# A change to a kernel

A Trainium2 kernel in raw Bass. Each change is traced through the code before it is run; then its result is given, and at the end why.

## The inputs

From the reference program:

~~~python
kernel_name = 'mk_decoder_preln_d1_seqx_r4_4fdc66'
~~~

The reference program's inputs, by name, type and shape:

~~~text
x: float32 [16, 256, 256]
ctx_1024: float32 [16, 77, 256]
L0_attn_W: float32 [256, 768]
L0_xattn_Wq: float32 [256, 256]
L0_xattn_bq: float32 [256]
L0_xattn_Wk: float32 [256, 256]
L0_xattn_bk: float32 [256]
L0_xattn_Wv: float32 [256, 256]
L0_xattn_bv: float32 [256]
L0_ffn_Wfc_s: float32 [256, 1024]
L0_ffn_bfc_s: float32 [1024]
L0_ffn_Wproj_s: float32 [1024, 256]
L0_ffn_bproj_s: float32 [256]
L0_ffn_Wr: float32 [256, 8]
L0_ffn_Wfc: float32 [8, 256, 1024]
L0_ffn_bfc: float32 [8, 1024]
L0_ffn_Wproj: float32 [8, 1024, 256]
L0_ffn_bproj: float32 [8, 256]
~~~

## The kernel

This version passes the check below. Parts that the changes do not touch are left out, as marked.

~~~python
from contextlib import ExitStack
import concourse.bass as bass
from concourse import mybir
F32 = mybir.dt.float32
F16 = mybir.dt.float16
I32 = mybir.dt.int32
U32 = mybir.dt.uint32
ALU = mybir.AluOpType
ACT = mybir.ActivationFunctionType
AX = mybir.AxisListType
ds = bass.ds
P = 128
LN_EPS = 1e-5
ATTN_EPS = 1e-6
W_SCALE = 256.0
A_SCALE = 16.0
UNSCALE = 1.0 / (W_SCALE * A_SCALE)
LAG = 4
def decoder_layer(nc, x, ctx_in, attn_w, wq_in, bq_in, wk_in, bk_in, wv_in, bv_in,
                  fc_s, bfc_s, proj_s, bproj_s, wr_in, fc, bfc, proj, bproj, out):
    B, S, D = x.shape
    CK = ctx_in.shape[1]
    E, _, H = fc.shape
    T = B * S
    TB = S // P
    TILES = T // P
    DK = D // P
    FC = H // P
    BLK = S
    NSH = T // BLK
    NRT = 2 * T // BLK + E - 1
    NBLK = NSH + NRT
    ROW = D + E + 1
    HALVES = 2 * (E + 1)
    SCALE = float(D) ** -0.5
    assert S == 256 and D == 256 and H == 1024 and CK <= P
    rows_dram = nc.dram_tensor("rows_by_expert", [NRT * BLK, ROW], F32).ap()
    x2_dram = nc.dram_tensor("x2_residual", [T, D], F32).ap()
    def tiles_of(ap, b):
        return ap.rearrange("(b t p) n -> b p t n", t=TB, p=P)[ds(b, 1)].rearrange("b p t n -> p (b t) n")
    out_rows = out.rearrange("b s d -> (b s) d")
    x_rows = x.rearrange("b s d -> (b s) d")
    with ExitStack() as stack:
        def sb(name, shape, dt):
            return stack.enter_context(nc.sbuf_tensor(name, shape, dt))
        def pb(name, shape, dt=F32):
            return stack.enter_context(nc.psum_tensor(name, shape, dt))
        def sem(name):
            return stack.enter_context(nc.semaphore(name))
        w1 = sb("w1_parts", [P, HALVES * 2048], F16)
        w2 = sb("w2_parts", [P, HALVES * 2048], F16)
        rows = sb("rows", [P, TILES, ROW], F32)
        rows16 = rows[:, :, :].bitcast(F16)
# ... lines 54 to 65 left out
        mv = sb("mean_var", [P, 3, TB, 2], F32)
# ... lines 67 to 69 left out
        rstd = sb("rstd", [P, 3 * TB], F32)
        nmax = sb("nmax", [P, TB], F32)
        nbias = sb("nbias", [P, TB], F32)
        psum_p = sb("p_sum", [P, TB], F32)
# ... lines 74 to 76 left out
        lg = sb("logits", [P, TB, E], F32)
        max8 = sb("max8", [P, TB, 8], F32)
        max8_at = sb("max8_at", [P, TB, 8], U32)
        top = sb("top_values", [P, TILES, 2], F32)
        top_f = sb("top_experts", [P, TILES, 2], F32)
        dest = sb("dest_rows", [P, 2, TILES], I32)
        blk_expert = sb("block_expert", [P, NRT], I32)
        FW = ROW * TB + 512 + 1024 + 512 + 1024 + 512 + 256
        fbuf = sb("expert_buffers", [P, FW], F32)
        at = [0]
        def cut(n):
            at[0] += n
            return fbuf[:, at[0] - n:at[0]]
# ... lines 90 to 102 left out
        def lend(n, pattern=None, **dims):
            for r in regions:
                if r[2] - r[1] >= n:
                    r[1] += n
                    ap = r[0][:, r[1] - n:r[1]]
                    return ap.rearrange(pattern, **dims) if pattern else ap
            raise ValueError("no room")
# ... lines 110 to 113 left out
        xn = [lend(TB * D, "p (t n) -> p t n", t=TB) for _ in range(3)]
        xnT = [lend(DK * S, "p (k n) -> p k n", k=DK) for _ in range(3)]
        expk = lend(TB * D, "p (t n) -> p t n", t=TB)
        expq = lend(DK * S, "p (k n) -> p k n", k=DK)
        kfeat = lend(TB * D, "p (t n) -> p t n", t=TB)
        qfeatT = lend(DK * S, "p (k n) -> p k n", k=DK)
        q2T = lend(DK * S, "p (k n) -> p k n", k=DK)
# ... lines 121 to 124 left out
        k2T = lend(DK * CK, "p (k n) -> p k n", k=DK)
        v2 = lend(D)
        bv = lend(D)
        prob = lend(TB * CK, "p (t n) -> p t n", t=TB)
# ... lines 129 to 133 left out
        def scratch(n):
            route[0][1] += n
            return tail2[:, route[0][1] - n:route[0][1]]
        TE = TILES * E
        def te(ap):
            return ap.rearrange("p (t e) -> p t e", e=E)
# ... lines 140 to 167 left out
        bank_kv = pb("bank_kv", [P, 2, 512])
# ... lines 169 to 173 left out
        qps = bank3[:, :].rearrange("p (k n) -> p k n", k=DK)
# ... lines 175 to 177 left out
        v2_ps = bank7[:, 0:D]
        sc_ps = bank7[:, 0:TB * CK].rearrange("p (t n) -> p t n", t=TB)
        pT_ps = bank7[:, 0:S]
        pv_ps = bank_kv[:, 0, :].rearrange("p (t n) -> p t n", t=TB)
        lg_ps = bank_kv[:, 1, 0:TB * E].rearrange("p (t n) -> p t n", t=TB)
# ... lines 183 to 186 left out
        s = {}
        for name in ("const_loaded x_loaded ctx_loaded w1_loaded w2_loaded x2_stored pads_stored "
                     "ident16_set ones_set ident_set pow_set biasT_done bias_ready "
                     "stats_part var_ready rstd_ready xn1_ready xn2_ready xn3_ready "
                     "t1_done t2_done t3_done t1_copied t2_copied t3_copied "
                     "kv_done q_done expk_ready v_copied expq_ready kmin kfeat_ready qmin qfeat_ready "
                     "state_done state_copied attn_done z_step x1_ready "
                     "ctxT_done ctxT_copied k2v2_done k2_ready v2_ready q2_done q2_ready "
                     "scores_done smax_step smax_ready p_ready rinv_ready pT_done pT_copied pv_done x2_ready "
# ... lines 196 to 201 left out
        def live(b):
            return not isinstance(b, int) or 0 <= b < B
        def got(eng, name, b):
            eng.wait_ge(s[name], b + 1)
        def got_if(eng, name, b):
            if isinstance(b, int):
                b = min(b, B - 1)
                if b < 0:
                    return
            eng.wait_ge(s[name], b + 1)
        def apart(eng):
            eng.wait_ge(s["const_loaded"], 10 * 16)
        def steps(eng, step, ahead=1):
            for i in range(-1, LAG + 1):
                step(i)
            with eng.Fori(LAG + 1, B - ahead) as i:
                step(i)
            for i in range(B - ahead, B + LAG):
                step(i)
        def half_of(i):
            if isinstance(i, int) and not LAG <= i < B:
                return 2 * E + i if i in (0, 1) else None
            return i - LAG
        def part_count(i):
            if isinstance(i, int) and not LAG <= i < B:
                return min(max(i, 0), 2)
            return i - (LAG - 2)
# ... lines 229 to 242 left out
        def is_last(G):
            return isinstance(G, int) and G == NBLK - 1
        def next_kind(G, routed):
            if is_last(G):
                return None
            return "routed" if routed or (isinstance(G, int) and G == NSH - 1) else "shared"
        @block.sync
        def _(sp):
            def load(dst, src):
                sp.dma_start(dst, src).then_inc(s["const_loaded"], 16)
# ... lines 253 to 267 left out
            def load_half(half, before):
                shared = isinstance(half, int) and half >= 2 * E
                a = w1_shared[half - 2 * E] if shared else w1_half[ds(half, 1)].rearrange("a p f -> p (a f)")
                c = w2_shared[half - 2 * E] if shared else w2_half[ds(half, 1)].rearrange("a p c n -> p (a c) n")
                sp.wait_ge(s["w_lo"], before)
                sp.dma_start(stage1[:, :], a).then_inc(s["w1_loaded"], 16)
                sp.dma_start(stage2[:, :, :], c).then_inc(s["w2_loaded"], 16)
            def step(i):
                if (half := half_of(i)) is not None:
                    load_half(half, part_count(i))
                b = i + 2
                if (isinstance(b, int) and 1 <= b < B) or not isinstance(b, int):
                    sp.wait_ge(s["x_loaded"], b * 16)
                    sp.dma_start(rows[:, ds(b * TB, TB), 0:D], tiles_of(x_rows, b)).then_inc(s["x_loaded"], 16)
                if live(i - 1):
                    b = i - 1
                    sp.wait_ge(s["ctxT_done"], b)
                    sp.dma_start(ctx_sb[0:CK, :], ctx_in[ds(b, 1)].rearrange("b s d -> s (b d)"))\
                        .then_inc(s["ctx_loaded"], 16)
                if live(i - 3):
                    b = i - 3
                    got(sp, "x2_ready", b)
                    sp.wait_ge(s["x2_stored"], b * 16)
                    sp.dma_start(tiles_of(x2_dram, b), rows[:, ds(b * TB, TB), 0:D])\
                        .then_inc(s["x2_stored"], 16)
            steps(sp, step, ahead=2)
            sp.wait_ge(s["logits_done"], B)
            sp.wait_ge(s["pads_stored"], 16)
            def load_b2(G, e):
                sp.wait_ge(s["y_read"], G)
                src = bproj_s.rearrange("(a n) -> a n", a=1) if isinstance(e, int) else bproj[ds(e, 1)]
                sp.dma_start(b2blk, src.broadcast_to([P, D])).then_inc(s["b2_loaded"], 16)
            def finish_shared(G):
                got(sp, "y_ready", G)
                sp.dma_start(tiles_of(out_rows, G), ybuf).then_inc(s["y_stored"], 16)
            def shared_block(G):
                if isinstance(G, int) and G == 0:
                    sp.wait_ge(s["x2_stored"], B * 16)
                else:
                    sp.wait_ge(s["y_ready"], G)
                sp.dma_start(x2blk, tiles_of(x2_dram, G)).then_inc(s["x2blk_loaded"], 16)
                load_b2(G, E)
                if not (isinstance(G, int) and G == 0):
                    finish_shared(G - 1)
            def last_halves(k):
                for q in range(k, k + 2):
                    load_half(2 * E - 4 + q, B - LAG + 2 + q)
# ... lines 315 to 323 left out
            def load_rows(n):
                sp.wait_ge(s["meta_taken"], n)
                sp.dma_start(xrow, tiles_of(rows_dram, n)).then_inc(s["xrow_loaded"], 16)
            def expert_of(n):
                return sp.value_load(blk_expert[0:1, ds(n, 1)], min_val=0, max_val=E - 1)
# ... lines 329 to 337 left out
        def _(pool):
# ... lines 339 to 353 left out
            pool.tensor_copy(ident16[:, :], ident[:, :]).then_inc(s["ident16_set"], 1)
            def step(k):
                pool.wait_ge(s["var_ready"], k + 1)
                pool.tensor_tensor(rstd[:, :], var_eps[:, :], minus_half[:, :], ALU.pow).then_inc(s["rstd_ready"], 1)
            with pool.Fori(0, B + LAG) as k:
                step(k)
            pool.wait_ge(s["logits_done"], B)
            pool.wait_ge(s["xf_ready"], B)
            pool.iota(iota_i, [[0, TILES], [1, E]], base=0, channel_multiplier=0).then_inc(s["route_iota"], 1)
            pool.iota(iota_blk_i, [[1, NRT]], base=0, channel_multiplier=0).then_inc(s["route_iota"], 1)
# ... lines 364 to 398 left out
        def _(act):
            def copy(dst, src, name):
                act.activation(dst, src, ACT.Copy).then_inc(s[name], 1)
            def convert_hi(half, before):
                act.wait_ge(s["w1_loaded"], (before + 1) * 16)
                act.wait_ge(s["w2_loaded"], (before + 1) * 16)
                act.activation(w1[:, ds(half * 2048, 1024)], stage1[:, :], ACT.Copy, scale=W_SCALE)
                act.activation(w2[:, ds(half * 2048, 1024)], stage2[:, :, :].rearrange("p c n -> p (c n)"),
                               ACT.Copy, scale=W_SCALE).then_inc(s["w_hi"], 1)
            def step(i):
                if live(i - 3):
                    b = i - 3
                    got(act, "smax_ready", b)
                    got_if(act, "pT_done", b - 1)
                    for t in range(TB):
                        op = act.activation(prob[:, t, :], sc_ps[:, t, :], ACT.Exp, bias=nbias[:, t:t + 1],
                                            scale=SCALE, accum_out=psum_p[:, t:t + 1])
                    op.then_inc(s["p_ready"], 1)
                if live(i):
                    got(act, "t1_done", i)
                    copy(xnT[0], tr, "t1_copied")
                if live(i - 1):
                    got(act, "state_done", i - 1)
                    copy(state, bank_st[:, :, 0:D + 1], "state_copied")
                if live(i):
                    got(act, "kv_done", i)
                    got_if(act, "kfeat_ready", i - 1)
                    act.activation(expk, bank_kv[:, :, 0:D], ACT.Exp).then_inc(s["expk_ready"], 1)
                    copy(vones[:, :, 0:D], bank_kv[:, :, D:2 * D], "v_copied")
                    got(act, "q_done", i)
                    got_if(act, "qfeat_ready", i - 1)
                    act.activation(expq, qps, ACT.Exp).then_inc(s["expq_ready"], 1)
                if live(i - 3):
                    got(act, "pT_done", i - 3)
                    got_if(act, "pv_done", i - 4)
                    copy(probT[0:CK, :], pT_ps[0:CK, :], "pT_copied")
                if live(i - 2):
                    got(act, "t2_done", i - 2)
                    copy(xnT[1], tr, "t2_copied")
                    got(act, "ctxT_done", i - 2)
                    copy(ctxT, ctxT_ps, "ctxT_copied")
                if live(i - 4):
                    got(act, "t3_done", i - 4)
                    copy(xnT[2], tr, "t3_copied")
                if live(i - 2):
                    got(act, "k2v2_done", i - 2)
                    for m in range(DK):
                        op = act.activation(k2T[:, m, :], k2T_ps[:, m, :], ACT.Identity, bias=bk[:, m:m + 1])
                    op.then_inc(s["k2_ready"], 1)
                    got(act, "q2_done", i - 2)
                    for m in range(DK):
                        op = act.activation(q2T[:, m, :], q2ps[:, m, :], ACT.Identity, bias=bq[:, m:m + 1])
                    op.then_inc(s["q2_ready"], 1)
                if (half := half_of(i)) is not None:
                    convert_hi(half, part_count(i))
            act.wait_ge(s["biasT_done"], 1)
            copy(bias_cols[:, :], q2ps.rearrange("p k n -> p (k n)")[:, 0:NB1 + 2 * DK], "bias_ready")
            act.wait_ge(s["bias_ready"], 1)
            steps(act, step)
            act.wait_ge(s["route_step"], 1)
            act.activation(edlog, dlog, ACT.Exp).then_inc(s["exp_gate"], 1)
            def body(G, parity, routed, before):
                e = E
                if routed:
                    e = act.value_load(blk_expert[0:1, ds(G - NSH, 1)], min_val=0, max_val=E - 1)
                for f in range(FC):
                    got(act, "up_done", FC * G + f)
                    if not (isinstance(G, int) and FC * G + f < 2):
                        act.wait_ge(s["g_ready"], FC * G + (f - 1))
                    bias = bias_cols[:, ds(e * FC + f, 1)]
                    act.activation(g32[f % 2], hid[f % 2][:, 0:BLK], ACT.Gelu_apprx_tanh, bias=bias,
                                   scale=UNSCALE).then_inc(s["gelu_done"], 1)
                    if f == 5 and not is_last(G):
                        got(act, "rowT_done", G + 1)
                        copy(xT[1 - parity].rearrange("p k l n -> p (k l n)"), rowT_ps, "xT_ready")
                    if isinstance(G, int) and G in (0, NSH - 1) and f in (2, 6):
                        q = 2 * (G > 0) + (f == 6)
                        act.wait_ge(s["routed"], 1)
                        convert_hi(2 * E - 4 + q, B - LAG + 2 + q)
# ... lines 478 to 482 left out
        def _(dve):
            route_count = [0]
            def chain(op, name, count, own=False):
                op.then_inc(s[name], 1)
                if own:
                    apart(dve)
                dve.wait_ge(s[name], count)
            def convert_lo(half, before):
                dve.wait_ge(s["w_hi"], before + 1)
                for w, stage in ((w1, stage1[:, :]), (w2, stage2[:, :, :].rearrange("p c n -> p (c n)"))):
                    op = dve.scalar_tensor_tensor(w[:, ds(half * 2048 + 1024, 1024)], stage, W_SCALE,
                                                  w[:, ds(half * 2048, 1024)], ALU.mult, ALU.subtract)
                op.then_inc(s["w_lo"], 1)
            def step(i):
                if live(i - 3):
                    b = i - 3
                    got(dve, "scores_done", b)
                    got_if(dve, "p_ready", b - 1)
                    chain(dve.reduce_max(nmax[:, :], sc_ps, AX.X, negate=True), "smax_step", b + 1)
                    dve.tensor_scalar(nbias[:, :], nmax[:, :], SCALE, None, ALU.mult).then_inc(s["smax_ready"], 1)
                if live(i):
                    got(dve, "expk_ready", i)
                    chain(dve.tensor_scalar(expk, expk, 1.0, None, ALU.min), "kmin", i + 1)
                    got(dve, "v_copied", i)
                    got_if(dve, "state_done", i - 1)
                    dve.scalar_tensor_tensor(kfeat, bank_kv[:, :, 0:D], 1.0, expk, ALU.add, ALU.max)\
                        .then_inc(s["kfeat_ready"], 1)
                if live(i - 3):
                    got(dve, "p_ready", i - 3)
                    dve.reciprocal(rinv[:, :], psum_p[:, :]).then_inc(s["rinv_ready"], 1)
                if live(i - 1):
# ... lines 514 to 518 left out
                    for t in range(TB):
                        r = rows[:, ds(b * TB + t, 1), 0:D].rearrange("p a n -> p (a n)")
                        op = dve.scalar_tensor_tensor(r, bank_st[:, t, 0:D], zinv[:, t:t + 1], r, ALU.mult, ALU.add)
                    op.then_inc(s["x1_ready"], 1)
                if live(i):
                    got(dve, "expq_ready", i)
                    chain(dve.tensor_scalar(expq, expq, 1.0, None, ALU.min), "qmin", i + 1)
                    dve.scalar_tensor_tensor(qfeatT, qps, 1.0, expq, ALU.add, ALU.max).then_inc(s["qfeat_ready"], 1)
                if live(i - 3):
                    b = i - 3
                    got(dve, "rinv_ready", b)
                    got(dve, "pv_done", b)
                    for t in range(TB):
                        r = rows[:, ds(b * TB + t, 1), 0:D].rearrange("p a n -> p (a n)")
                        op = dve.scalar_tensor_tensor(r, pv_ps[:, t, :], rinv[:, t:t + 1], r, ALU.mult, ALU.add)
                    op.then_inc(s["x2_ready"], 1)
                if live(i - 2):
                    b = i - 2
                    got(dve, "k2_ready", b)
                    dve.tensor_tensor(v2[0:CK, :], v2_ps[0:CK, :], bv[0:CK, :], ALU.add).then_inc(s["v2_ready"], 1)
                norms = [(0, i + 1), (1, i - 1), (2, i - 3)]
                norms = [(n, b) for n, b in norms if live(b)]
                if norms:
                    k = i + 1
                    for n, b in norms:
                        apart(dve)
                        if n == 0:
# ... lines 546 to 548 left out
                        for t in range(TB):
                            r = rows[:, ds(b * TB + t, 1), 0:D].rearrange("p a n -> p (a n)")
                            op = dve.bn_stats(stats[:, n, t, :], r)
                    chain(op, "stats_part", 2 * k + 1, own=True)
                    for n, b in norms:
                        for t in range(TB):
                            op = dve.bn_aggr(mv[:, n, t, :], stats[:, n, t, :])
                    chain(op, "stats_part", 2 * k + 2)
                    dve.tensor_scalar(var_eps[:, :].rearrange("p (n t) -> p n t", n=3), mv[:, :, :, 1], LN_EPS, None,
                                      ALU.add).then_inc(s["var_ready"], 1)
                if live(i - 4):
                    b = i - 4
                    got(dve, "logits_done", b)
                    chain(dve.tensor_copy(lg[:, :, :], lg_ps), "logits_copied", b + 1, own=True)
                    for t in range(TB):
                        op = dve.max(max8[:, t, :], lg[:, t, :])
                    chain(op, "max_step", b + 1, own=True)
                    for t in range(TB):
                        op = dve.max_index(max8_at[:, t, :], max8[:, t, :], lg[:, t, :])
                    chain(op, "top_step", b + 1)
                    dve.tensor_copy(top[:, ds(b * TB, TB), :], max8[:, :, 0:2])
                    dve.tensor_copy(top_f[:, ds(b * TB, TB), :], max8_at[:, :, 0:2]).then_inc(s["top_ready"], 1)
                    dve.wait_ge(s["x2_stored"], (b + 1) * 16)
                    hi = rows16[:, ds(b * TB, TB), 0:D]
                    lo = rows16[:, ds(b * TB, TB), D:2 * D]
                    chain(dve.tensor_scalar(hi, xn[2], A_SCALE, None, ALU.mult), "hi_step", b + 1)
                    dve.scalar_tensor_tensor(lo, xn[2], A_SCALE, hi, ALU.mult, ALU.subtract).then_inc(s["xf_ready"], 1)
                if norms:
                    dve.wait_ge(s["rstd_ready"], k + 1)
                    for n, b in norms:
                        got_if(dve, f"t{n + 1}_done", b - 1)
                        if n == 2:
                            got_if(dve, "xf_ready", b - 1)
                        for t in range(TB):
                            r = rows[:, ds(b * TB + t, 1), 0:D].rearrange("p a n -> p (a n)")
                            op = dve.tensor_scalar(xn[n][:, t, :], r, mv[:, n, t, 0:1],
                                                   rstd[:, n * TB + t:n * TB + t + 1], ALU.subtract, ALU.mult)
                        op.then_inc(s[f"xn{n + 1}_ready"], 1)
                if (half := half_of(i)) is not None:
                    convert_lo(half, part_count(i))
            dve.memset(mv[:, :, :, :], 1.0)
            dve.memset(vones[:, :, D:D + 1], 1.0)
            dve.memset(ones16[:, :], 1.0).then_inc(s["ones_set"], 1)
            dve.wait_ge(s["ones_set"], 1)
            dve.wait_ge(s["const_loaded"], 10 * 16)
            steps(dve, step)
            def then(op):
                route_count[0] += 1
                chain(op, "route_step", route_count[0])
            def over_e(ap):
                return ap.rearrange("p (t a) -> p t a", a=1).broadcast_to([P, TILES, E])
            dve.wait_ge(s["top_ready"], B)
            dve.wait_ge(s["w_lo"], 2 + B - LAG)
            then(dve.tensor_tensor(dlog, top[:, :, 1], top[:, :, 0], ALU.subtract))
# ... lines 603 to 660 left out
            def body(G, parity, routed, before):
                for f in range(FC):
                    c = FC * G + f
                    got(dve, "gelu_done", c)
                    if not (isinstance(c, int) and c < 4):
                        dve.wait_ge(s["down_done"], c - 3)
                    g = gs[f % 4]
                    chain(dve.tensor_scalar(g[:, 0, :], g32[f % 2], A_SCALE, None, ALU.mult), "g_hi", c + 1)
                    dve.scalar_tensor_tensor(g[:, 1, :], g32[f % 2], A_SCALE, g[:, 0, :], ALU.mult, ALU.subtract)\
                        .then_inc(s["g_ready"], 1)
                    if f == 2 and not (isinstance(G, int) and G == 0):
                        evacuate(G - 1, 1 - parity, shared=before == "shared")
                    if f == 6 and next_kind(G, routed) == "routed":
                        n = G + (1 - NSH)
                        expert = dve.value_load(blk_expert[0:1, ds(n, 1)], min_val=0, max_val=E - 1)
                        got(dve, "rowT_done", G + 1)
                        if not (isinstance(n, int) and n < 2):
                            dve.wait_ge(s["y_added"], (n - 1) * (16 * TB))
                        dve.tensor_copy(gate[1 - parity][:, :],
                                        xrow[:, :, ds(expert + D, 1)].rearrange("p t a -> p (t a)"))
                        dve.tensor_copy(token[1 - parity][:, :], xrow[:, :, ROW - 1].bitcast(I32))\
                            .then_inc(s["meta_taken"], 1)
                    if isinstance(G, int) and G in (0, NSH - 1) and f in (2, 6):
                        q = 2 * (G > 0) + (f == 6)
                        convert_lo(2 * E - 4 + q, B - LAG + 2 + q)
# ... lines 686 to 689 left out
        def _(pe):
            def tile(t):
                return slice(t * P, (t + 1) * P)
            def transpose_norm(n):
                for t in range(TB):
                    for k in range(DK):
                        op = pe.transpose(tr[:, k, tile(t)], xn[n][:, t, tile(k)], ident[:, :])
                return op
            def step(i):
                if live(i - 3):
                    b = i - 3
                    got(pe, "q2_ready", b)
                    got(pe, "v2_ready", b)
                    for t in range(TB):
                        for m in range(DK):
                            op = pe.matmul(sc_ps[:, t, :], q2T[:, m, tile(t)], k2T[:, m, :], start=m == 0, stop=m == DK - 1)
                    op.then_inc(s["scores_done"], 1)
                if live(i):
                    got(pe, "xn1_ready", i)
                    got_if(pe, "t3_copied", i - 5)
                    transpose_norm(0).then_inc(s["t1_done"], 1)
                if live(i - 1):
                    b = i - 1
                    got(pe, "kfeat_ready", b)
                    got_if(pe, "x1_ready", b - 1)
                    for m in range(DK):
                        for t in range(TB):
                            op = pe.matmul(bank_st[:, m, 0:D + 1], kfeat[:, t, tile(m)], vones[:, t, :],
                                           start=t == 0, stop=t == TB - 1)
                    op.then_inc(s["state_done"], 1)
                if live(i):
                    got(pe, "t1_copied", i)
                    got_if(pe, "x2_ready", i - 4)
                    got_if(pe, "logits_copied", i - 5)
                    for t in range(TB):
                        for k in range(DK):
                            op = pe.matmul(bank_kv[:, t, :], xnT[0][:, k, tile(t)], wqkv[:, k, D:3 * D],
                                           start=k == 0, stop=k == DK - 1)
                    op.then_inc(s["kv_done"], 1)
                    got_if(pe, "qfeat_ready", i - 1)
                    for m in range(DK):
                        for k in range(DK):
                            op = pe.matmul(qps[:, m, :], wqkv[:, k, tile(m)], xnT[0][:, k, :],
                                           start=k == 0, stop=k == DK - 1)
                    op.then_inc(s["q_done"], 1)
                if live(i - 3):
                    got(pe, "p_ready", i - 3)
# ... lines 737 to 759 left out
                if live(i - 3):
                    b = i - 3
                    got(pe, "pT_copied", b)
                    got_if(pe, "kfeat_ready", i)
                    for t in range(TB):
                        op = pe.matmul(pv_ps[:, t, :], probT[0:CK, tile(t)], v2[0:CK, :], start=True, stop=True)
                    op.then_inc(s["pv_done"], 1)
# ... lines 767 to 784 left out
                    op.then_inc(s["q2_done"], 1)
                if live(i - 4):
                    got(pe, "t3_copied", i - 4)
                    got_if(pe, "kfeat_ready", i)
                    for t in range(TB):
                        for k in range(DK):
                            op = pe.matmul(lg_ps[:, t, :], xnT[2][:, k, tile(t)], wr[:, k, :], start=k == 0, stop=k == DK - 1)
                    op.then_inc(s["logits_done"], 1)
            pe.wait_ge(s["const_loaded"], 10 * 16)
            pe.wait_ge(s["ident_set"], 2)
            pe.wait_ge(s["ident16_set"], 1)
            pe.wait_ge(s["ones_set"], 1)
            n = NB1 + 2 * DK
            pe.transpose(bank6[:, 0:n], bias_rows[0:n, :], ident[0:n, 0:n]).then_inc(s["biasT_done"], 1)
            pe.wait_ge(s["bias_ready"], 1)
            steps(pe, step)
            def transpose_rows(source):
                for k in range(DK):
                    for part in range(2):
                        for t in range(TB):
                            at = ((k * 2 + part) * TB + t) * P
                            op = pe.transpose(rowT_ps[:, at:at + P], source(t, part, k), ident16[:, :])
                op.then_inc(s["rowT_done"], 1)
            def shared_source(G):
                def source(t, part, k):
                    at = part * D + k * P
                    return rows16[:, ds(G * TB + t, 1), at:at + P].rearrange("p a n -> p (a n)")
                return source
            xrow16 = xrow.bitcast(F16)
            def routed_source(t, part, k):
                at = part * D + k * P
                return xrow16[:, t, at:at + P]
            def up(G, parity, e, f):
                c = FC * G + f
                if not (isinstance(c, int) and c < 2):
                    pe.wait_ge(s["gelu_done"], c - 1)
                x = xT[parity]
                for k in range(DK):
                    w_hi, w_lo = (w1[:, ds(e * 4096 + (k * 2048 + part * 1024 + f * P), P)] for part in range(2))
                    pe.matmul(hid[f % 2][:, 0:BLK], w_hi, x[:, k, 0, :], start=k == 0, stop=False)
                    pe.matmul(hid[f % 2][:, 0:BLK], w_hi, x[:, k, 1, :], start=False, stop=False)
                    op = pe.matmul(hid[f % 2][:, 0:BLK], w_lo, x[:, k, 0, :], start=False, stop=k == DK - 1)
                op.then_inc(s["up_done"], 1)
# ... lines 828 to 840 left out
            def body(G, parity, routed, before):
                def expert_of(n):
                    return pe.value_load(blk_expert[0:1, ds(n, 1)], min_val=0, max_val=E - 1)
                if isinstance(G, int) and G == NSH:
                    pe.wait_ge(s["routed"], 1)
                e = expert_of(G - NSH) if routed else E
                e_before = expert_of(G - (NSH + 1)) if before == "routed" else E
                for f in range(FC):
                    if f == 0:
                        got(pe, "xT_ready", G)
                    up(G, parity, e, f)
                    if f >= 2:
                        down(G, parity, e, f - 2)
                    elif before is not None:
                        down(G - 1, 1 - parity, e_before, FC - 2 + f)
                    if f == 4 and not is_last(G):
                        if next_kind(G, routed) == "routed":
                            pe.wait_ge(s["xrow_loaded"], 16 * (G + (2 - NSH)))
                            transpose_rows(routed_source)
                        else:
                            transpose_rows(shared_source(G + 1))
                if is_last(G):
                    for f in range(FC - 2, FC):
                        down(G, parity, e, f)
# ... lines 865 to 876 left out
_INS = ['x', 'ctx_1024', 'L0_attn_W', 'L0_xattn_Wq', 'L0_xattn_bq', 'L0_xattn_Wk', 'L0_xattn_bk', 'L0_xattn_Wv',
        'L0_xattn_bv', 'L0_ffn_Wfc_s', 'L0_ffn_bfc_s', 'L0_ffn_Wproj_s', 'L0_ffn_bproj_s', 'L0_ffn_Wr',
        'L0_ffn_Wfc', 'L0_ffn_bfc', 'L0_ffn_Wproj', 'L0_ffn_bproj']
def kernel(**inputs):
# ... lines 881 to 885 left out
    for name in _INS:
        a = np.ascontiguousarray(inputs[name])
        arrays["in_" + name] = a
        args.append(nc.dram_tensor("in_" + name, a.shape, mybir.dt.from_np(a.dtype), kind="ExternalInput").ap())
    out = nc.dram_tensor("out", inputs["x"].shape, F32, kind="ExternalOutput").ap()
# ... lines 891 to 894 left out
~~~

## The check

Each version is built for the chip and then run in the instruction-level simulator with its race detector on. The run must end, and the outputs must be finite and agree with the reference within bounds. A version can fail by a data race, a semaphore race, a deadlock, NaN or inf, wrong values, a read of memory that it has not written, or a refusal by the build. The simulator fills memory that was never written with NaN and refuses most reads of bytes that still belong to an earlier tile.

## Change 1, to the kernel above

~~~diff
--- before.py
+++ after.py
@@ -187,9 +187,9 @@
         s = {}
         for name in ("const_loaded x_loaded ctx_loaded w1_loaded w2_loaded x2_stored pads_stored "
                      "ident16_set ones_set ident_set pow_set biasT_done bias_ready "
-                     "stats_part var_ready rstd_ready xn1_ready xn2_ready xn3_ready "
+                     "sums_step stats_step var_ready rstd_ready xn1_ready xn2_ready xn3_ready "
                      "t1_done t2_done t3_done t1_copied t2_copied t3_copied "
-                     "kv_done q_done expk_ready v_copied expq_ready kmin kfeat_ready qmin qfeat_ready "
+                     "kv_done q_done expk_ready v_copied expq_ready reluk_ready reluq_ready kfeat_ready qfeat_ready "
                      "state_done state_copied attn_done z_step x1_ready "
                      "ctxT_done ctxT_copied k2v2_done k2_ready v2_ready q2_done q2_ready "
                      "scores_done smax_step smax_ready p_ready rinv_ready pT_done pT_copied pv_done x2_ready "
@@ -211,12 +211,12 @@
             eng.wait_ge(s[name], b + 1)
         def apart(eng):
             eng.wait_ge(s["const_loaded"], 10 * 16)
-        def steps(eng, step, ahead=1):
-            for i in range(-1, LAG + 1):
+        def steps(eng, step, first, end):
+            for i in range(-2, first):
                 step(i)
-            with eng.Fori(LAG + 1, B - ahead) as i:
+            with eng.Fori(first, end) as i:
                 step(i)
-            for i in range(B - ahead, B + LAG):
+            for i in range(end, B + LAG + 1):
                 step(i)
         def half_of(i):
             if isinstance(i, int) and not LAG <= i < B:
@@ -275,7 +275,7 @@
             def step(i):
                 if (half := half_of(i)) is not None:
                     load_half(half, part_count(i))
-                b = i + 2
+                b = i + 3
                 if (isinstance(b, int) and 1 <= b < B) or not isinstance(b, int):
                     sp.wait_ge(s["x_loaded"], b * 16)
                     sp.dma_start(rows[:, ds(b * TB, TB), 0:D], tiles_of(x_rows, b)).then_inc(s["x_loaded"], 16)
@@ -290,7 +290,7 @@
                     sp.wait_ge(s["x2_stored"], b * 16)
                     sp.dma_start(tiles_of(x2_dram, b), rows[:, ds(b * TB, TB), 0:D])\
                         .then_inc(s["x2_stored"], 16)
-            steps(sp, step, ahead=2)
+            steps(sp, step, LAG, B - 3)
             sp.wait_ge(s["logits_done"], B)
             sp.wait_ge(s["pads_stored"], 16)
             def load_b2(G, e):
@@ -355,7 +355,7 @@
             def step(k):
                 pool.wait_ge(s["var_ready"], k + 1)
                 pool.tensor_tensor(rstd[:, :], var_eps[:, :], minus_half[:, :], ALU.pow).then_inc(s["rstd_ready"], 1)
-            with pool.Fori(0, B + LAG) as k:
+            with pool.Fori(0, B + LAG + 1) as k:
                 step(k)
             pool.wait_ge(s["logits_done"], B)
             pool.wait_ge(s["xf_ready"], B)
@@ -406,24 +406,28 @@
                 act.activation(w2[:, ds(half * 2048, 1024)], stage2[:, :, :].rearrange("p c n -> p (c n)"),
                                ACT.Copy, scale=W_SCALE).then_inc(s["w_hi"], 1)
             def step(i):
-                if live(i - 3):
-                    b = i - 3
-                    got(act, "smax_ready", b)
-                    got_if(act, "pT_done", b - 1)
-                    for t in range(TB):
-                        op = act.activation(prob[:, t, :], sc_ps[:, t, :], ACT.Exp, bias=nbias[:, t:t + 1],
-                                            scale=SCALE, accum_out=psum_p[:, t:t + 1])
-                    op.then_inc(s["p_ready"], 1)
                 if live(i):
                     got(act, "t1_done", i)
                     copy(xnT[0], tr, "t1_copied")
                 if live(i - 1):
                     got(act, "state_done", i - 1)
                     copy(state, bank_st[:, :, 0:D + 1], "state_copied")
+                if live(i - 3):
+                    b = i - 3
+                    got(act, "smax_ready", b)
+                    got_if(act, "pT_done", b - 1)
+                    for t in range(TB):
+                        op = act.activation(prob[:, t, :], sc_ps[:, t, :], ACT.Exp, bias=nbias[:, t:t + 1],
+                                            scale=SCALE, accum_out=psum_p[:, t:t + 1])
+                    op.then_inc(s["p_ready"], 1)
+                if (half := half_of(i)) is not None:
+                    convert_hi(half, part_count(i))
                 if live(i):
                     got(act, "kv_done", i)
                     got_if(act, "kfeat_ready", i - 1)
                     act.activation(expk, bank_kv[:, :, 0:D], ACT.Exp).then_inc(s["expk_ready"], 1)
+                    got_if(act, "state_done", i - 1)
+                    act.activation(kfeat, bank_kv[:, :, 0:D], ACT.Relu).then_inc(s["reluk_ready"], 1)
                     copy(vones[:, :, 0:D], bank_kv[:, :, D:2 * D], "v_copied")
                     got(act, "q_done", i)
                     got_if(act, "qfeat_ready", i - 1)
@@ -435,6 +439,10 @@
                 if live(i - 2):
                     got(act, "t2_done", i - 2)
                     copy(xnT[1], tr, "t2_copied")
+                if live(i):
+                    got_if(act, "attn_done", i - 1)
+                    act.activation(qfeatT, qps, ACT.Relu).then_inc(s["reluq_ready"], 1)
+                if live(i - 2):
                     got(act, "ctxT_done", i - 2)
                     copy(ctxT, ctxT_ps, "ctxT_copied")
                 if live(i - 4):
@@ -449,12 +457,10 @@
                     for m in range(DK):
                         op = act.activation(q2T[:, m, :], q2ps[:, m, :], ACT.Identity, bias=bq[:, m:m + 1])
                     op.then_inc(s["q2_ready"], 1)
-                if (half := half_of(i)) is not None:
-                    convert_hi(half, part_count(i))
             act.wait_ge(s["biasT_done"], 1)
             copy(bias_cols[:, :], q2ps.rearrange("p k n -> p (k n)")[:, 0:NB1 + 2 * DK], "bias_ready")
             act.wait_ge(s["bias_ready"], 1)
-            steps(act, step)
+            steps(act, step, LAG + 1, B)
             act.wait_ge(s["route_step"], 1)
             act.activation(edlog, dlog, ACT.Exp).then_inc(s["exp_gate"], 1)
             def body(G, parity, routed, before):
@@ -493,20 +499,55 @@
                     op = dve.scalar_tensor_tensor(w[:, ds(half * 2048 + 1024, 1024)], stage, W_SCALE,
                                                   w[:, ds(half * 2048, 1024)], ALU.mult, ALU.subtract)
                 op.then_inc(s["w_lo"], 1)
+            def layer_norm(n, b):
+                got_if(dve, f"t{n + 1}_done", b - 1)
+                if n == 2:
+                    got_if(dve, "xf_ready", b - 1)
+                for t in range(TB):
+                    r = rows[:, ds(b * TB + t, 1), 0:D].rearrange("p a n -> p (a n)")
+                    op = dve.tensor_scalar(xn[n][:, t, :], r, mv[:, n, t, 0:1],
+                                           rstd[:, n * TB + t:n * TB + t + 1], ALU.subtract, ALU.mult)
+                op.then_inc(s[f"xn{n + 1}_ready"], 1)
             def step(i):
+                if live(i - 5):
+                    got(dve, "logits_done", i - 5)
+                    dve.tensor_copy(lg[:, :, :], lg_ps).then_inc(s["logits_copied"], 1)
+                if live(i + 1) or live(i - 2) or live(i - 4):
+                    dve.wait_ge(s["rstd_ready"], i + 2)
+                for n, b in ((1, i - 2), (2, i - 4), (0, i + 1)):
+                    if live(b):
+                        layer_norm(n, b)
                 if live(i - 3):
                     b = i - 3
                     got(dve, "scores_done", b)
                     got_if(dve, "p_ready", b - 1)
                     chain(dve.reduce_max(nmax[:, :], sc_ps, AX.X, negate=True), "smax_step", b + 1)
                     dve.tensor_scalar(nbias[:, :], nmax[:, :], SCALE, None, ALU.mult).then_inc(s["smax_ready"], 1)
+                if live(i - 4):
+                    b = i - 4
+                    dve.wait_ge(s["x2_stored"], (b + 1) * 16)
+                    got(dve, "xn3_ready", b)
+                    hi = rows16[:, ds(b * TB, TB), 0:D]
+                    lo = rows16[:, ds(b * TB, TB), D:2 * D]
+                    chain(dve.tensor_scalar(hi, xn[2], A_SCALE, None, ALU.mult), "hi_step", b + 1)
+                    dve.scalar_tensor_tensor(lo, xn[2], A_SCALE, hi, ALU.mult, ALU.subtract).then_inc(s["xf_ready"], 1)
+                if live(i - 5):
+                    b = i - 5
+                    apart(dve)
+                    got(dve, "logits_copied", b)
+                    for t in range(TB):
+                        op = dve.max(max8[:, t, :], lg[:, t, :])
+                    chain(op, "max_step", b + 1, own=True)
+                    for t in range(TB):
+                        op = dve.max_index(max8_at[:, t, :], max8[:, t, :], lg[:, t, :])
+                    chain(op, "top_step", b + 1)
+                    dve.tensor_copy(top[:, ds(b * TB, TB), :], max8[:, :, 0:2])
+                    dve.tensor_copy(top_f[:, ds(b * TB, TB), :], max8_at[:, :, 0:2]).then_inc(s["top_ready"], 1)
+                if (half := half_of(i)) is not None:
+                    convert_lo(half, part_count(i))
                 if live(i):
-                    got(dve, "expk_ready", i)
-                    chain(dve.tensor_scalar(expk, expk, 1.0, None, ALU.min), "kmin", i + 1)
-                    got(dve, "v_copied", i)
-                    got_if(dve, "state_done", i - 1)
-                    dve.scalar_tensor_tensor(kfeat, bank_kv[:, :, 0:D], 1.0, expk, ALU.add, ALU.max)\
-                        .then_inc(s["kfeat_ready"], 1)
+                    got(dve, "reluk_ready", i)
+                    dve.scalar_tensor_tensor(kfeat, expk, 1.0, kfeat, ALU.min, ALU.add).then_inc(s["kfeat_ready"], 1)
                 if live(i - 3):
                     got(dve, "p_ready", i - 3)
                     dve.reciprocal(rinv[:, :], psum_p[:, :]).then_inc(s["rinv_ready"], 1)
@@ -521,9 +562,8 @@
                         op = dve.scalar_tensor_tensor(r, bank_st[:, t, 0:D], zinv[:, t:t + 1], r, ALU.mult, ALU.add)
                     op.then_inc(s["x1_ready"], 1)
                 if live(i):
-                    got(dve, "expq_ready", i)
-                    chain(dve.tensor_scalar(expq, expq, 1.0, None, ALU.min), "qmin", i + 1)
-                    dve.scalar_tensor_tensor(qfeatT, qps, 1.0, expq, ALU.add, ALU.max).then_inc(s["qfeat_ready"], 1)
+                    got(dve, "reluq_ready", i)
+                    dve.scalar_tensor_tensor(qfeatT, expq, 1.0, qfeatT, ALU.min, ALU.add).then_inc(s["qfeat_ready"], 1)
                 if live(i - 3):
                     b = i - 3
                     got(dve, "rinv_ready", b)
@@ -532,14 +572,8 @@
                         r = rows[:, ds(b * TB + t, 1), 0:D].rearrange("p a n -> p (a n)")
                         op = dve.scalar_tensor_tensor(r, pv_ps[:, t, :], rinv[:, t:t + 1], r, ALU.mult, ALU.add)
                     op.then_inc(s["x2_ready"], 1)
-                if live(i - 2):
-                    b = i - 2
-                    got(dve, "k2_ready", b)
-                    dve.tensor_tensor(v2[0:CK, :], v2_ps[0:CK, :], bv[0:CK, :], ALU.add).then_inc(s["v2_ready"], 1)
-                norms = [(0, i + 1), (1, i - 1), (2, i - 3)]
-                norms = [(n, b) for n, b in norms if live(b)]
+                norms = [(n, b) for n, b in ((0, i + 2), (1, i - 1), (2, i - 3)) if live(b)]
                 if norms:
-                    k = i + 1
                     for n, b in norms:
                         apart(dve)
                         if n == 0:
@@ -549,49 +583,23 @@
                         for t in range(TB):
                             r = rows[:, ds(b * TB + t, 1), 0:D].rearrange("p a n -> p (a n)")
                             op = dve.bn_stats(stats[:, n, t, :], r)
-                    chain(op, "stats_part", 2 * k + 1, own=True)
+                    chain(op, "sums_step", i + 3, own=True)
                     for n, b in norms:
                         for t in range(TB):
                             op = dve.bn_aggr(mv[:, n, t, :], stats[:, n, t, :])
-                    chain(op, "stats_part", 2 * k + 2)
+                    chain(op, "stats_step", i + 3)
                     dve.tensor_scalar(var_eps[:, :].rearrange("p (n t) -> p n t", n=3), mv[:, :, :, 1], LN_EPS, None,
                                       ALU.add).then_inc(s["var_ready"], 1)
-                if live(i - 4):
-                    b = i - 4
-                    got(dve, "logits_done", b)
-                    chain(dve.tensor_copy(lg[:, :, :], lg_ps), "logits_copied", b + 1, own=True)
-                    for t in range(TB):
-                        op = dve.max(max8[:, t, :], lg[:, t, :])
-                    chain(op, "max_step", b + 1, own=True)
-                    for t in range(TB):
-                        op = dve.max_index(max8_at[:, t, :], max8[:, t, :], lg[:, t, :])
-                    chain(op, "top_step", b + 1)
-                    dve.tensor_copy(top[:, ds(b * TB, TB), :], max8[:, :, 0:2])
-                    dve.tensor_copy(top_f[:, ds(b * TB, TB), :], max8_at[:, :, 0:2]).then_inc(s["top_ready"], 1)
-                    dve.wait_ge(s["x2_stored"], (b + 1) * 16)
-                    hi = rows16[:, ds(b * TB, TB), 0:D]
-                    lo = rows16[:, ds(b * TB, TB), D:2 * D]
-                    chain(dve.tensor_scalar(hi, xn[2], A_SCALE, None, ALU.mult), "hi_step", b + 1)
-                    dve.scalar_tensor_tensor(lo, xn[2], A_SCALE, hi, ALU.mult, ALU.subtract).then_inc(s["xf_ready"], 1)
-                if norms:
-                    dve.wait_ge(s["rstd_ready"], k + 1)
-                    for n, b in norms:
-                        got_if(dve, f"t{n + 1}_done", b - 1)
-                        if n == 2:
-                            got_if(dve, "xf_ready", b - 1)
-                        for t in range(TB):
-                            r = rows[:, ds(b * TB + t, 1), 0:D].rearrange("p a n -> p (a n)")
-                            op = dve.tensor_scalar(xn[n][:, t, :], r, mv[:, n, t, 0:1],
-                                                   rstd[:, n * TB + t:n * TB + t + 1], ALU.subtract, ALU.mult)
-                        op.then_inc(s[f"xn{n + 1}_ready"], 1)
-                if (half := half_of(i)) is not None:
-                    convert_lo(half, part_count(i))
+                if live(i - 2):
+                    b = i - 2
+                    got(dve, "k2_ready", b)
+                    dve.tensor_tensor(v2[0:CK, :], v2_ps[0:CK, :], bv[0:CK, :], ALU.add).then_inc(s["v2_ready"], 1)
             dve.memset(mv[:, :, :, :], 1.0)
             dve.memset(vones[:, :, D:D + 1], 1.0)
             dve.memset(ones16[:, :], 1.0).then_inc(s["ones_set"], 1)
             dve.wait_ge(s["ones_set"], 1)
             dve.wait_ge(s["const_loaded"], 10 * 16)
-            steps(dve, step)
+            steps(dve, step, LAG + 2, B - 2)
             def then(op):
                 route_count[0] += 1
                 chain(op, "route_step", route_count[0])
@@ -696,14 +704,6 @@
                         op = pe.transpose(tr[:, k, tile(t)], xn[n][:, t, tile(k)], ident[:, :])
                 return op
             def step(i):
-                if live(i - 3):
-                    b = i - 3
-                    got(pe, "q2_ready", b)
-                    got(pe, "v2_ready", b)
-                    for t in range(TB):
-                        for m in range(DK):
-                            op = pe.matmul(sc_ps[:, t, :], q2T[:, m, tile(t)], k2T[:, m, :], start=m == 0, stop=m == DK - 1)
-                    op.then_inc(s["scores_done"], 1)
                 if live(i):
                     got(pe, "xn1_ready", i)
                     got_if(pe, "t3_copied", i - 5)
@@ -711,12 +711,21 @@
                 if live(i - 1):
                     b = i - 1
                     got(pe, "kfeat_ready", b)
+                    got(pe, "v_copied", b)
                     got_if(pe, "x1_ready", b - 1)
                     for m in range(DK):
                         for t in range(TB):
                             op = pe.matmul(bank_st[:, m, 0:D + 1], kfeat[:, t, tile(m)], vones[:, t, :],
                                            start=t == 0, stop=t == TB - 1)
                     op.then_inc(s["state_done"], 1)
+                if live(i - 3):
+                    b = i - 3
+                    got(pe, "q2_ready", b)
+                    got(pe, "v2_ready", b)
+                    for t in range(TB):
+                        for m in range(DK):
+                            op = pe.matmul(sc_ps[:, t, :], q2T[:, m, tile(t)], k2T[:, m, :], start=m == 0, stop=m == DK - 1)
+                    op.then_inc(s["scores_done"], 1)
                 if live(i):
                     got(pe, "t1_copied", i)
                     got_if(pe, "x2_ready", i - 4)
@@ -726,7 +735,7 @@
                             op = pe.matmul(bank_kv[:, t, :], xnT[0][:, k, tile(t)], wqkv[:, k, D:3 * D],
                                            start=k == 0, stop=k == DK - 1)
                     op.then_inc(s["kv_done"], 1)
-                    got_if(pe, "qfeat_ready", i - 1)
+                    got_if(pe, "reluq_ready", i - 1)
                     for m in range(DK):
                         for k in range(DK):
                             op = pe.matmul(qps[:, m, :], wqkv[:, k, tile(m)], xnT[0][:, k, :],
@@ -760,7 +769,7 @@
                 if live(i - 3):
                     b = i - 3
                     got(pe, "pT_copied", b)
-                    got_if(pe, "kfeat_ready", i)
+                    got_if(pe, "v_copied", i)
                     for t in range(TB):
                         op = pe.matmul(pv_ps[:, t, :], probT[0:CK, tile(t)], v2[0:CK, :], start=True, stop=True)
                     op.then_inc(s["pv_done"], 1)
@@ -785,7 +794,7 @@
                     op.then_inc(s["q2_done"], 1)
                 if live(i - 4):
                     got(pe, "t3_copied", i - 4)
-                    got_if(pe, "kfeat_ready", i)
+                    got_if(pe, "v_copied", i)
                     for t in range(TB):
                         for k in range(DK):
                             op = pe.matmul(lg_ps[:, t, :], xnT[2][:, k, tile(t)], wr[:, k, :], start=k == 0, stop=k == DK - 1)
@@ -797,7 +806,7 @@
             n = NB1 + 2 * DK
             pe.transpose(bank6[:, 0:n], bias_rows[0:n, :], ident[0:n, 0:n]).then_inc(s["biasT_done"], 1)
             pe.wait_ge(s["bias_ready"], 1)
-            steps(pe, step)
+            steps(pe, step, LAG + 1, B)
             def transpose_rows(source):
                 for k in range(DK):
                     for part in range(2):
~~~

### Trace

1. The diff in order.
- Semaphores: `sums_step`, `stats_step`, `reluk_ready` and `reluq_ready` replace `stats_part`, `kmin` and `qmin`, a net growth of one.
- `steps(first, end)` now starts at -2 and ends at B+LAG.
- SP loads x for i+3.
- Pool runs B+LAG+1 trips.
- ACT: the probability exp and `convert_hi` move, and Relu is added into `kfeat` and `qfeatT`.
- DVE: norms are applied at the top of the next step, the logits copy is one step later, the feature ops read SBUF only, and the `v2` add comes last.
- PE: scores move after state, a `v_copied` wait is added, and three waits are renamed.

2. Trip ranges, with LAG=4.
- SP: Python -2..3, loop 4..B-4, Python B-3..B+4. Loads cover b=1 (i=-2) through b=B-1 (i=B-4).
- ACT and PE: -2..4, 5..B-1, B..B+4.
- DVE: -2..5, 6..B-3, B-2..B+4.
- Inside DVE's loop every `live` is true for real: i+2≤B-1 and i-5≥1. In ACT's and PE's, i≤B-1 and i-5≥0. The ranges are sound.

3. Do the norm counts match Pool? Norms exist for i=-2..B+2, which is B+5 `var_ready` increments, and Pool makes B+5. Step i leaves count i+3, and step i+1 waits `rstd_ready` for (i+1)+2. First: step -2 gives 1 and step -1 waits 1. Last: step B+2 gives B+5 and step B+3 waits B+5. `sums_step` and `stats_step` wait i+3, first 1. They match.

4. Are `mv`, `var_eps` and `rstd` intact for their readers? At step 6 the norms applied are (1,4), (2,2), (0,7). Step 5's statistics were (0,7), (1,4), (2,2): the same three. Step 6 overwrites them later in DVE order. Its `var_eps` write follows `wait_ge(s["rstd_ready"], i + 2)`, so Pool has finished reading. `rstd` changes only after the next `var_ready`. The first `var_eps` op reads all the variances in `mv`, which the memset filled and `ones_set` covers.

5. Are the rows in the right state? x1 of block b is added at step b+1, measured in that step and normalised at b+2; x2 is added at b+3. x2 is measured at b+3 and normalised at b+4, before hi/lo overwrite the rows. Those writes wait for both `x2_stored` and `xn3_ready`; `xn[2]` is rewritten only after `xf_ready` of the previous block. The wait lines inside the statistics loop (546 to 548) are left out and unchanged.

6. Feature values: previously max(x+1, min(exp x,1)), now min(exp x,1)+relu(x). For x≥0 both give 1+x; for x<0 both give exp x. The operands are [P,2,256] SBUF, all from partition 0, and ACT may read PSUM. Legal and equal.

7. Feature ordering. Relu into `kfeat` waits `state_done` i-1, the last read of the old block. DVE waits `reluk_ready`; `expk` was written earlier on ACT's FIFO queue, so its lost wait is covered. Relu into `qfeatT` waits `attn_done` i-1, and `reluq_ready` likewise covers `expq`. `vones` lost DVE's `v_copied` wait, but PE gains `got(pe, "v_copied", b)`.

8. Did PE lose `qfeat_ready` before attention? The wait ahead of the q matmul became `reluq_ready`, which is enough for the bank. Attention reads `qfeatT` in left-out lines. At i=B the q section is not live, yet attention of B-1 runs, and no printed wait supplied `qfeat_ready` there in the passing kernel either. An own wait in the attention part is therefore implied, and the diff leaves it alone.

9. `bank_kv`. The kv product's readers are Exp, Relu and the v copy, all on ACT, with v last. Waiting `v_copied` i before pv and logits covers both banks. The next kv waits `x2_ready` i-4, `logits_copied` i-5 and, through the state section, `v_copied` i-1.
In the drain, kv and its `logits_copied` wait are absent. Can logits of i-4 overwrite `lg_ps` before it is copied? DVE step i copies block i-5 before `layer_norm(2, i-4)`, and those logits need `xn3_ready`, then t3 and `t3_copied`. That chain orders it.

10. `bank7`. Scores at step i wait `v2_ready` i-3, given at the end of DVE step i-1, so v2's PSUM read precedes the overwrite. `v2` in SBUF is rewritten after `pv_done` i-3, waited in the same DVE step. `k2_ready` separates ACT's and DVE's reads.

11. Deadlock, middle trip i=8.
- DVE starts with logits 3 (PE step 7), `rstd` 10, `t1_done` 8 (PE step 8's first work, needing xn1 from DVE step 7) and t2/t3 from PE step 7.
- Scores 5 need DVE step 7 only. ACT then gets `smax_ready`.
- `convert_hi` needs SP step 8, whose predecessors need `x2_ready` 4 and `ctxT_done` 6, all from step 7.
- `convert_lo` follows. kv 8 needs `logits_copied` 3, DVE's first instruction in the step.
- ACT's `attn_done` 7 wait comes after the pT and t2 copies. PE's lines 737 to 759 are left out, but DVE's old q feature already followed x1 and hence attention, so PE could not need q feature 8 before it.
No cycle is visible.

12. The end. Block B-1's xf comes at step B+3, while its logits copy now comes at B+4: their order is reversed. Could a consumer of `xf_ready` B overwrite `lg_ps`? Pool writes iotas in SBUF, while `lg` and `max8` are separate buffers. PE's first expert matmuls need `xT_ready`, and ACT's printed `wait_ge(s["route_step"], 1)` stands before anything it does for the blocks; DVE gives that after `top_ready` B, hence after the copy. Only the first row transposes into `rowT_ps` could run earlier. Their wait and the bank of `rowT_ps` are left out, so this stays an unseen risk.

13. DVE hazards on itself: `lg` is waited through `logits_copied` before `dve.max`, hi through `hi_step`, and `nmax` through `smax_step`. `nbias` is guarded by `p_ready` i-4. These close.

14. Weighing. Counts, ranges and printed hazards hold. The riskiest new access is the delayed `lg_ps` copy: in the loop PE's `logits_copied` i-5 wait closes it, and in the drain the xn3 to t3 chain does. At the hand-over only the bank of `rowT_ps` remains open. The forecast is a pass, with a data race there as the main alternative.

Verdict before the run: it passes the check (chance of passing: 77 in 100).

### Result

The version passed the check.

## Why change 1 passed

A near version failed with a data race:

~~~text
RaceCondition: Single-core race (core 0)
READ(expert_buffers) without proper synchronization with prior op WRITE(expert_buffers) which is Activation instruction #7, but this READ is only synchronized with Activation instructions through #6.
Prior Instruction I-610 : ACT Activation out=[dt.float32@expert_buffers_set+512:[[4370, 128], [257, 2], [1, 256]]] in=[dt.float32@bank_kv_set+256:[[1024, 128], [512, 2], [1, 256]], 0, 1, 0] func=ActivationFunctionType.Copy  update:S[v_copied]++1
[cut]
~~~

From that version to this one:

~~~diff
--- before.py
+++ after.py
@@ -188,5 +188,5 @@
         for name in ("const_loaded x_loaded ctx_loaded w1_loaded w2_loaded x2_stored pads_stored "
                      "ident16_set ones_set ident_set pow_set biasT_done bias_ready "
-                     "stats_part var_ready rstd_ready xn1_ready xn2_ready xn3_ready "
+                     "sums_step stats_step var_ready rstd_ready xn1_ready xn2_ready xn3_ready "
                      "t1_done t2_done t3_done t1_copied t2_copied t3_copied "
                      "kv_done q_done expk_ready v_copied expq_ready reluk_ready reluq_ready kfeat_ready qfeat_ready "
@@ -584,9 +584,9 @@
                             r = rows[:, ds(b * TB + t, 1), 0:D].rearrange("p a n -> p (a n)")
                             op = dve.bn_stats(stats[:, n, t, :], r)
-                    chain(op, "stats_part", 2 * i + 5, own=True)
+                    chain(op, "sums_step", i + 3, own=True)
                     for n, b in norms:
                         for t in range(TB):
                             op = dve.bn_aggr(mv[:, n, t, :], stats[:, n, t, :])
-                    chain(op, "stats_part", 2 * i + 6)
+                    chain(op, "stats_step", i + 3)
                     dve.tensor_scalar(var_eps[:, :].rearrange("p (n t) -> p n t", n=3), mv[:, :, :, 1], LN_EPS, None,
                                       ALU.add).then_inc(s["var_ready"], 1)
@@ -712,4 +712,5 @@
                     b = i - 1
                     got(pe, "kfeat_ready", b)
+                    got(pe, "v_copied", b)
                     got_if(pe, "x1_ready", b - 1)
                     for m in range(DK):
~~~

The easiest break was PE's state matmul, which reads both `kfeat[:, t, tile(m)]` and `vones[:, t, :]`. In the passing kernel DVE waited `got(dve, "v_copied", i)` before it incremented `kfeat_ready`, so PE's one wait covered both buffers. The change drops that wait: DVE now waits `reluk_ready`, which ACT gives before `copy(vones[:, :, 0:D], ..., "v_copied")`. So `kfeat_ready` vouches only for ACT work up to the Relu. The added `got(pe, "v_copied", b)` restores the missing edge.

The near version lacked that line. Its message names I-610, the Copy from `bank_kv` that updates `v_copied`, as Activation instruction #7, with the READ synchronized only through #6. Counting ACT's code gives the bias copy, the `xnT[0]` copy, two `convert_hi` activations, Exp, Relu as #6 and the v copy as #7. The reader's id is cut; it is likely the state matmul, since the 257-element step matches `vones` and the added wait stands there.

The deciding rule comes from the message and the code: a semaphore incremented before a later write orders nothing about that write. The Trainium skill likewise says engines run in parallel and synchronize only through semaphores.

The trace in hindsight. The forecast was right. Step 7 decided it: DVE's lost `v_copied` wait is replaced by PE's own.
Step 11 is false in "Scores 5 need DVE step 7 only": `got(pe, "q2_ready", b)` also needs ACT step 7, and the scores now stand behind PE's step-8 transpose and state matmul. Its conclusion of no cycle stands.
Step 8 is false in "no printed wait supplied `qfeat_ready` there in the passing kernel either". At i=B the scores wait `got(pe, "v2_ready", b)` with b=B-3, and DVE gives that in its step B-1 after the q feature of block B-1, so this wait covers `qfeatT` in both kernels. An own wait in the attention part is therefore not implied, though the conclusion that the order holds stands.
Steps 8, 11 and 12 leaned on left-out lines: where attention waits for `qfeatT`, where it sits against x1, and the bank and wait of `rowT_ps`. The pass settles these for the simulator's check only; a chip was not run.

To carry over. When a producer's completion signal is moved ahead of a second write that it used to cover, list every consumer that relied on it for both buffers and check that each one waits for something that covers the second write, such as its own semaphore or one incremented by a later compute instruction of the same engine.
